# A change to a kernel

A Trainium2 kernel in Tile for eight cores. Each change is traced through the code before it is run; then its result is given, and at the end why.

## The reference

~~~python
import numpy as np
import jax
import jax.numpy as jnp
def _softmax(x, axis=-1):
    return jax.nn.softmax(x, axis=axis)
def _gelu(x):
    return jax.nn.gelu(x, approximate=True)
def _silu(x):
    return jax.nn.silu(x)
def _sigmoid(x):
    return jax.nn.sigmoid(x)
def _layernorm(x, axis=-1, eps=1e-05):
    m = jnp.mean(x, axis=axis, keepdims=True)
    v = jnp.var(x, axis=axis, keepdims=True)
    return (x - m) / jnp.sqrt(v + eps)
def _scatter_add(tgt, idx, src, axis=0):
    return tgt.at[idx].add(src)
def _segment_sum(src, seg, n):
    return jax.ops.segment_sum(src, seg, n)
kernel_name = 'mk_adj_preln_d2_adj_r2_1492f6'
def setup_float32(seed: int=0):
    np.random.seed(seed)
    _w = jnp.asarray
    def _rec_inputs():
        import jax
        import jax.numpy as jnp
        _gk = jax.random.key(0)
        x = -0.0005207 + 1.001 * jax.random.normal(jax.random.fold_in(_gk, 1), (8192, 128), jnp.float32)
        _a = jax.random.bernoulli(jax.random.fold_in(_gk, 2), 0.000244141, (8192, 8192))
        _a = jnp.logical_or(_a, jnp.swapaxes(_a, -1, -2))
        _a = jnp.logical_or(_a, jnp.eye(8192, dtype=bool))
        _af = _a.astype(jnp.float32)
        adj = _af
        return (x, adj)
    x, adj = _rec_inputs()
    def _L0_gnn_setup():
        import jax, jax.numpy as jnp
        import numpy as np
        NEG_INF = -9000000000000000.0
        ALPHA = 0.2
        key = jax.random.key(0)
        ks = jax.random.split(key, 8)
        N, F = (4096, 128)
        h = jax.random.normal(ks[0], (N, F), dtype=jnp.float32)
        adj = jax.random.randint(ks[1], (N, N), 0, 2).astype(jnp.float32)
        W = jax.random.normal(ks[2], (F, F), dtype=jnp.float32) * 0.05
        a = jax.random.normal(ks[3], (2 * F, 1), dtype=jnp.float32) * 0.05
        w_ih = jax.random.normal(ks[4], (3 * F, F), dtype=jnp.float32) * 0.05
        w_hh = jax.random.normal(ks[5], (3 * F, F), dtype=jnp.float32) * 0.05
        b_ih = jax.random.normal(ks[6], (3 * F,), dtype=jnp.float32) * 0.05
        b_hh = jax.random.normal(ks[7], (3 * F,), dtype=jnp.float32) * 0.05
        return {'h': h, 'adj': adj, 'W': W, 'a': a, 'w_ih': w_ih, 'w_hh': w_hh, 'b_ih': b_ih, 'b_hh': b_hh}
    _L0_gnn_all = _L0_gnn_setup()
    _L0_gnn_in = {k: v for k, v in _L0_gnn_all.items() if k in ('W', 'a', 'w_ih', 'w_hh', 'b_ih', 'b_hh')}
    del _L0_gnn_all
    def _L1_gnn_setup():
        import jax, jax.numpy as jnp
        import numpy as np
        N_NODES = 8192
        D_FEAT = 128
        key = jax.random.key(0)
        k1, k2, k3 = jax.random.split(key, 3)
        x = jax.random.normal(k1, (N_NODES, D_FEAT), dtype=jnp.float32)
        adj_matrix = jax.random.uniform(k2, (N_NODES, N_NODES), dtype=jnp.float32) / N_NODES
        W = jax.random.normal(k3, (D_FEAT, D_FEAT), dtype=jnp.float32) / np.sqrt(D_FEAT)
        b = jnp.zeros((D_FEAT,), dtype=jnp.float32)
        return {'x': x, 'adj_matrix': adj_matrix, 'W': W, 'b': b}
    _L1_gnn_all = _L1_gnn_setup()
    _L1_gnn_in = {k: v for k, v in _L1_gnn_all.items() if k in ('W', 'b')}
    del _L1_gnn_all
    return {'x': x, 'adj': adj, 'L0_gnn_W': _L0_gnn_in['W'], 'L0_gnn_a': _L0_gnn_in['a'], 'L0_gnn_w_ih': _L0_gnn_in['w_ih'], 'L0_gnn_w_hh': _L0_gnn_in['w_hh'], 'L0_gnn_b_ih': _L0_gnn_in['b_ih'], 'L0_gnn_b_hh': _L0_gnn_in['b_hh'], 'L1_gnn_W': _L1_gnn_in['W'], 'L1_gnn_b': _L1_gnn_in['b']}
def reference_float32(x, adj, L0_gnn_W, L0_gnn_a, L0_gnn_w_ih, L0_gnn_w_hh, L0_gnn_b_ih, L0_gnn_b_hh, L1_gnn_W, L1_gnn_b):
    import jax
    import jax.numpy as jnp
    def _L0_gnn_ref(h, adj, W, a, w_ih, w_hh, b_ih, b_hh):
        import jax, jax.numpy as jnp
        import numpy as np
        NEG_INF = -9000000000000000.0
        ALPHA = 0.2
        F_out = W.shape[1]
        Wh = h @ W
        src = Wh @ a[:F_out]
        dst = Wh @ a[F_out:]
        e = jax.nn.leaky_relu(src + dst.T, ALPHA)
        att = jnp.where(adj > 0, e, NEG_INF)
        att = jax.nn.softmax(att, axis=1)
        h_prime = att @ Wh
        gi = h_prime @ w_ih.T + b_ih
        gh = h @ w_hh.T + b_hh
        i_r, i_z, i_n = jnp.split(gi, 3, axis=1)
        h_r, h_z, h_n = jnp.split(gh, 3, axis=1)
        r = jax.nn.sigmoid(i_r + h_r)
        z = jax.nn.sigmoid(i_z + h_z)
        n = jnp.tanh(i_n + r * h_n)
        return (1.0 - z) * n + z * h
    def _L1_gnn_ref(x, adj_matrix, W, b):
        import jax, jax.numpy as jnp
        import numpy as np
        N_NODES = 8192
        D_FEAT = 128
        h = jnp.einsum('nd,ed->ne', x, W) + b
        return jnp.matmul(adj_matrix, h)
    h = jnp.maximum(_layernorm(x, axis=-1), 0.0)
    x = x + _L0_gnn_ref(h, adj, L0_gnn_W, L0_gnn_a, L0_gnn_w_ih, L0_gnn_w_hh, L0_gnn_b_ih, L0_gnn_b_hh)
    h = jnp.maximum(_layernorm(x, axis=-1), 0.0)
    x = x + _L1_gnn_ref(h, adj, L1_gnn_W, L1_gnn_b)
    return x
_drawn_inputs = setup_float32
def setup_float32(seed=0):
    import zlib
    import numpy as np
    out = dict(_drawn_inputs(seed))
    spreads = {'L1_gnn_b': (0.0, 0.1)}
    factors = {'L0_gnn_a': 8.0, 'L0_gnn_b_hh': 4.693}
    for name, (base, spread) in spreads.items():
        noise = np.random.default_rng([zlib.crc32(name.encode()), seed]).standard_normal(out[name].shape)
        drawn = base * np.exp(spread * noise) if base else spread * noise
        out[name] = jnp.asarray(drawn.astype(out[name].dtype))
    for name, factor in factors.items():
        out[name] = (out[name] * factor).astype(out[name].dtype)
    return out
def setup_inputs():
    return {k: jnp.asarray(v).astype(jnp.bfloat16) for k, v in setup_float32(0).items()}
def reference(**inputs):
    out = reference_float32(**{k: v.astype(jnp.float32) for k, v in inputs.items()})
    return jax.tree.map(lambda v: v.astype(jnp.bfloat16), out)
~~~

## The kernel

This version passes the check below.

~~~python
from concourse import mybir
import concourse.bass as bass
NC_ALL = ("core_a", "core_b", "hbm")
GROUPS = [list(range(8))]
A = mybir.AluOpType
F = mybir.ActivationFunctionType
BF = mybir.dt.bfloat16
F32 = mybir.dt.float32
I32 = mybir.dt.int32
ET = mybir.EngineType
AG = "R p f -> S p R f"
PW = 132
LIM = 36.0
LEAD = 4
SAFE = 9.8
EPS = 2.0 ** -100
BIG = 1e25
def input_shard_spec():
    return {"x": (NC_ALL, None), "adj": (NC_ALL, None)}
def kernel(tc, ins, outs):
    with tc.manual_schedule(engines={ET.PE, ET.Activation, ET.DVE, ET.Pool, ET.SP}):
        body(tc, ins, outs)
def body(tc, ins, outs):
    nc = tc.nc
    out = outs[0]
    V, S, P, G = nc.vector, nc.scalar, nc.tensor, nc.gpsimd
    adj = ins["adj"].rearrange("(h p t) c -> h p t c", h=2, p=128, t=4)
    with tc.sbuf_pool(name="cst", bufs=1) as cst, \
            tc.sbuf_pool(name="stg", bufs=3) as stg, \
            tc.sbuf_pool(name="wrk", bufs=1) as wrk, \
            tc.sbuf_pool(name="xp", bufs=4) as xp, \
            tc.sbuf_pool(name="mp", bufs=2) as mp, \
            tc.sbuf_pool(name="tp", bufs=1) as tpool, \
            tc.psum_pool(name="pt", bufs=2) as ppt, \
            tc.psum_pool(name="pa", bufs=2) as ppa, \
            tc.psum_pool(name="pm", bufs=2) as ppm:
        def misc(name):
            return ppm.tile([128, 512], F32, name=name, tag="misc")
        def bank(name):
            return ppa.tile([128, 512], F32, name=name, tag="scr")
        drow = nc.dram_tensor("drow", [1, 8192], F32)
        order = [(hj, R) for hj in range(2) for R in range(8)]
        chs, pTs, Ts, Xs = {}, {}, {}, {}
        def load(n):
            h, (hj, R) = n // 16, order[n % 16]
            if n < 6:
                ch = tpool.tile([128, 4, 512], BF, name=f"ch{n}", tag=f"T{16 + n}")
            else:
                ch = stg.tile([128, 4, 512], BF, name="ch")
            chs[n] = ch
            if n == 4:
                V.memset(ch[:, 0, 0:2], 0.0)
            c0 = R * 1024 + hj * 512
            nc.sync.dma_start(out=ch[:], in_=adj[h][:, :, c0:c0 + 512])
        def trans(n, tjs=(0, 1, 2, 3)):
            if n not in pTs:
                pTs[n] = ppt.tile([128, 4, 512], BF, name="pT")
            pT = pTs[n]
            for tj in tjs:
                for t in range(4):
                    P.transpose(pT[:, tj, t * 128:(t + 1) * 128], chs[n][:, t, tj:tj + 509:4], ident[:])
        def evac(n, sl=slice(0, 4), eng="act"):
            key = (n // 16, order[n % 16])
            if key not in Ts:
                Ts[key] = tpool.tile([128, 4, 512], BF, name=f"T{n}", tag=f"T{n}")
            if eng == "act":
                S.activation(Ts[key][:, sl, :], pTs[n][:, sl, :], F.Copy)
            else:
                V.tensor_scalar(out=Ts[key][:, sl, :].bitcast(I32), in0=pTs[n][:, sl, :].bitcast(I32), scalar1=0, scalar2=None, op0=A.bitwise_or)
        def front(n):
            if n < 32:
                trans(n)
                evac(n)
                if 9 <= n + 3 < 32:
                    load(n + 3)
        Ms = {}
        WHOLE = (15, 31)
        def mask(n):
            T = Ts[n // 16, order[n % 16]]
            M = tpool.tile([128, 4, 512], BF, name=f"M{n}", tag=f"T{24 + n}") if n < 6 else mp.tile([128, 4, 512], BF, name="M")
            V.tensor_scalar(out=M[:], in0=T[:], scalar1=0.0, scalar2=None, op0=A.is_gt)
            Ms[n] = M
        def weigh(n):
            h, (hj, R) = n // 16, order[n % 16]
            X = xp.tile([128, 4, 512], BF, name="X")
            Xs[n] = X
            if n not in Ms:
                mask(n)
            M = Ms[n]
            for tj in (2, 3, 0, 1):
                c = R * 4 + tj
                V.tensor_scalar(out=X[:, tj, :], in0=rho[:, h, :], scalar1=rall[:, hj, c:c + 1], scalar2=1.0, op0=A.mult, op1=A.max)
                if tj == 3 and n not in WHOLE:
                    G.tensor_tensor(out=X[:, 2:4, :], in0=X[:, 2:4, :], in1=M[:, 2:4, :], op=A.mult)
            if n + 1 < 32 and n + 1 not in Ms:
                mask(n + 1)
            w = 4 if n in WHOLE else 2
            V.tensor_tensor(out=X[:, 0:w, :], in0=X[:, 0:w, :], in1=M[:, 0:w, :], op=A.mult)
        accs = {}
        def mm(n, tjs):
            if not 0 <= n < 32:
                return
            h, (hj, R) = n // 16, order[n % 16]
            for tj in tjs:
                for t in range(4):
                    P.matmul(accs[h][t // 2][:, (t % 2) * PW:(t % 2) * PW + 129],
                             lhsT=Xs[n][:, tj, t * 128:(t + 1) * 128],
                             rhs=whv[hj][:, R, tj, 0:129],
                             start=(n % 16 == 0 and tj == 0 and t % 2 == 0), stop=(n % 16 == 15 and tj == 3),
                             skip_group_check=True)
        xt = cst.tile([128, 2, 4, 128], BF, name="xt")
        xv = ins["x"].rearrange("(h p t) d -> h p t d", h=2, p=128, t=4)
        nc.sync.dma_start(out=xt[:, 0], in_=xv[0])
        wnat0 = cst.tile([128, 128], BF, name="wnat0")
        wnat = tpool.tile([128, 8, 128], BF, name="wnat", tag="T30")
        nc.scalar.dma_start(out=wnat0[:], in_=ins["L0_gnn_W"][:, :])
        avec = cst.tile([128, 2], BF, name="avec")
        nc.scalar.dma_start(out=avec[:], in_=ins["L0_gnn_a"].rearrange("(k f) o -> f (k o)", k=2))
        nc.sync.dma_start(out=xt[:, 1], in_=xv[1])
        for n in range(4):
            load(n)
        idf = tpool.tile([128, 128], F32, name="idf", tag="T29")
        V.memset(idf[:], 0.0)
        G.affine_select(out=idf[:], in_=idf[:], pattern=[[-1, 128]], compare_op=A.not_equal, fill=1.0, base=0, channel_multiplier=1)
        nhalf = cst.tile([128, 8], F32, name="nhalf")
        V.memset(nhalf[:], -0.5)
        ones2 = cst.tile([2, 128], BF, name="ones2")
        V.memset(ones2[:], 1.0)
        bias = cst.tile([2, 512], BF, name="bias")
        V.memset(bias[:], 0.0)
        pays = [cst.tile([128, 4, PW], BF, name=f"pay{hj}") for hj in range(2)]
        for p in pays:
            V.memset(p[:, :, 129], 0.0)
        ones = cst.tile([128, 128], BF, name="ones")
        G.memset(ones[:], 1.0)
        total = cst.tile([128, 128], BF, name="total")
        hsum = cst.tile([128, 3], F32, name="hsum")
        usq = cst.tile([128, 4], BF, name="usq")
        lim = cst.tile([128, 2], F32, name="lim")
        flag = cst.tile([1, 1], I32, name="flag")
        junk = tpool.tile([128, 512], BF, name="junk", tag="T31")
        ident = cst.tile([128, 128], BF, name="ident")
        V.tensor_copy(ident[:], idf[:])
        b1row = cst.tile([1, 128], BF, name="b1row")
        whs = [cst.tile([128, 8, 4 * PW], BF, name=f"wh{hj}", tag=f"wh{hj}") for hj in range(2)]
        wh = [w[:] for w in whs]
        whv = [w[:].rearrange("p r (k f) -> p r k f", f=PW) for w in whs]
        def stats(src, ntile, pre):
            st = wrk.tile([128, ntile, 6], F32, name=pre + "st")
            for k in range(ntile):
                V.bn_stats(out=st[:, k, :], in_=src(k))
            return stats_b(st, ntile, pre)
        def stats_a(h):
            st = wrk.tile([128, 4, 6], F32, name=f"a{h}st")
            for k in range(4):
                V.bn_stats(out=st[:, k, :], in_=xt[:, h, k, :])
            return st, 4, f"a{h}"
        def stats_b(st, ntile, pre):
            mv = wrk.tile([128, ntile, 2], F32, name=pre + "mv")
            rs = wrk.tile([128, ntile], F32, name=pre + "rs")
            for k in range(ntile):
                V.bn_aggr(out=mv[:, k, :], in_=st[:, k, :])
            V.tensor_scalar(out=rs[:], in0=mv[:, :, 1], scalar1=1e-5, scalar2=None, op0=A.add)
            G.tensor_tensor(out=rs[:], in0=rs[:], in1=nhalf[:, 0:ntile], op=A.pow)
            return mv, rs
        xf = xt[:].rearrange("p h t d -> p (h t) d")
        hn = cst.tile([128, 8, 128], BF, name="hn")
        hT = cst.tile([128, 8, 128], BF, name="hT")
        wT = cst.tile([128, 8, 128], BF, name="wT")
        wmat = cst.tile([128, 130], BF, name="wmat")
        wsb = cst.tile([128, 128], BF, name="wsb")
        rho = cst.tile([128, 2, 512], BF, name="rho")
        rall = cst.tile([128, 2, 32], F32, name="rall")
        dl = cst.tile([128, 2, 4], F32, name="dl")
        def norm(h, mv, rs, ts=(0, 1, 2, 3)):
            for t in ts:
                V.tensor_scalar(out=hn[:, 4 * h + t, :], in0=xf[:, 4 * h + t, :], scalar1=mv[:, t, 0:1], scalar2=rs[:, t:t + 1], op0=A.subtract, op1=A.mult)
        def flip(h):
            flip_pe(h)
            flip_dve(h)
        pxs = {}
        def flip_dve(h):
            V.tensor_scalar(out=hT[:, 4 * h:4 * h + 4, :], in0=pxs[h], scalar1=0.0, scalar2=None, op0=A.max)
        def flip_pe(h):
            px = misc("px")
            pv = px[:, 0:256].bitcast(BF).rearrange("p (k i) -> p k i", k=4)
            for t in range(4):
                P.transpose(pv[:, t, :], hn[:, 4 * h + t, :], ident[:])
            pxs[h] = pv
        def project(hj, mid=lambda: None):
            pay = pays[hj]
            pwh = [bank("pwh") for _ in range(2)]
            for t in range(4):
                P.matmul(pwh[t // 2][:, (t % 2) * 130:(t % 2) * 130 + 130], lhsT=hT[:, 4 * hj + t, :], rhs=wmat[:], start=t % 2 == 0, stop=True, skip_group_check=True)
            if hj == 0:
                P.matmul(pwh[0][:, 300:304], lhsT=ones[:], rhs=usq[:], start=False, stop=True, skip_group_check=True)
            mid()
            vs = [w[:, 0:260].rearrange("p (k f) -> p k f", f=130) for w in pwh]
            pv = pay[:].rearrange("p (b k) f -> p b k f", b=2)
            dv = dl[:, hj, :].rearrange("p (b k) -> p b k", b=2)
            for b in range(2):
                V.tensor_scalar(out=dv[:, b, :], in0=vs[b][:, :, 129], scalar1=-LIM, scalar2=LIM, op0=A.max, op1=A.min)
            S.activation(dl[:, hj, :], dl[:, hj, :], F.Exp, scale=0.2)
            for b in range(2):
                V.tensor_copy(pv[:, b, :, 130], vs[b][:, :, 129])
            for b in range(2):
                V.tensor_tensor(out=pv[:, b, :, 131], in0=vs[b][:, :, 129], in1=pv[:, b, :, 130], op=A.subtract)
            V.tensor_copy(pay[:, :, 128], dl[:, hj, :])
            for b in range(2):
                V.tensor_tensor(out=pv[:, b, :, 0:128], in0=vs[b][:, :, 0:128], in1=dv[:, b, :].unsqueeze(2).to_broadcast([128, 2, 128]), op=A.mult)
            if hj == 0:
                V.tensor_reduce(out=lim[:, 1:2], in_=pwh[0][:, 300:304], op=A.max, axis=mybir.AxisListType.X)
                V.tensor_scalar(out=lim[:, 0:1], in0=lim[:, 1:2], scalar1=SAFE, scalar2=3.2e12, op0=A.is_le, op1=A.mult)
                V.tensor_scalar(out=flag[:], in0=lim[0:1, 1:2], scalar1=SAFE, scalar2=None, op0=A.is_gt)
        def add_up(hj):
            S.activation(junk[:].rearrange("p (k f) -> p k f", k=4), hT[:, 4 * hj:4 * hj + 4, :], F.Copy, accum_out=hsum[:, hj:hj + 1])
            if hj == 1:
                S.activation(pays[1][:, 0, 129:130], hsum[:, 1:2], F.Identity, bias=hsum[:, 0:1])
        def rows(h):
            pr = misc("pr")
            P.matmul(pr[:], lhsT=wsb[:], rhs=hT[:, 4 * h:4 * h + 4, :], start=True, stop=True)
            S.activation(rho[:, h, :], pr[:], F.Exp, scale=0.8)
        def bound(h):
            V.tensor_scalar(out=rho[:, h, :], in0=rho[:, h, :], scalar1=lim[:, 0:1], scalar2=None, op0=A.min)
        def cols(hj):
            whc = wh[hj].rearrange("p r (k f) -> p (r k) f", f=PW)
            V.tensor_tensor(out=rall[:, hj, :], in0=whc[:, :, 130], in1=whc[:, :, 131], op=A.add)
            V.tensor_scalar(out=rall[:, hj, :], in0=rall[:, hj, :], scalar1=-LIM, scalar2=LIM, op0=A.max, op1=A.min)
            S.activation(rall[:, hj, :], rall[:, hj, :], F.Exp, scale=0.8)
        warm = misc("warm")
        for _ in range(36):
            P.matmul(warm[:, 0:128], lhsT=ident[:], rhs=ident[:], start=True, stop=True)
        def send(cc, hj):
            inc = cc.remote_dma_broadcast_einops(wh[hj], pays[hj][:].rearrange("p k f -> p (k f)"), remote_sem=cc.sems[hj], repeat=AG)
            cc.wait_inc(cc.sems[hj], inc, acquire=[wh[hj]])
        with tc.collective(replica_groups=GROUPS, shared_outs=wh, sems=2) as cc:
            pw = misc("pw")
            pwv = pw[:].bitcast(BF).rearrange("p (k i) -> p k i", k=8)
            P.transpose(pwv[:, 0, :], wnat0[:], ident[:])
            S.copy(wT[:, 0, :], pwv[:, 0, :])
            stt0 = stats_a(0)
            mv0, rs0 = stats_b(*stt0)
            V.tensor_copy(wmat[:, 0:128], wnat0[:])
            pwa = misc("pwa")
            P.matmul(pwa[:, 0:2], lhsT=wT[:, 0, :], rhs=avec[:], start=True, stop=True)
            S.copy(wmat[:, 128:130], pwa[:, 0:2])
            for k in range(2):
                S.activation(usq[:, 2 * k:2 * k + 2], wmat[:, 128:130], F.Relu, scale=1.0 - 2.0 * k)
            G.tensor_tensor(out=usq[:], in0=usq[:], in1=usq[:], op=A.mult)
            S.copy(wsb[:], pwa[:, 0:1].to_broadcast([128, 128]))
            stt1 = stats_a(1)
            norm(0, mv0, rs0)
            lo, hi = slice(0, 2), slice(2, 4)
            flip_pe(0)
            trans(0, (0, 1))
            evac(0, lo)
            mv1, rs1 = stats_b(*stt1)
            flip_dve(0)
            project(0, lambda: norm(1, mv1, rs1, (0, 1)))
            send(cc, 0)
            rows(0)
            add_up(0)
            trans(0, (2, 3))
            for n in range(4, 9):
                load(n)
            bound(0)
            norm(1, mv1, rs1, (2, 3))
            evac(0, hi, "dve")
            flip_pe(1)
            flip_dve(1)
            trans(1, (0, 1))
            evac(1, lo)
            add_up(1)
            project(1)
            send(cc, 1)
        trans(1, (2, 3))
        evac(1, hi)
        mask(0)
        cols(0)
        trans(2)
        evac(2)
        front(3)
        b_ih = ins["L0_gnn_b_ih"].rearrange("(o n) -> o n", o=1)
        b_hh = ins["L0_gnn_b_hh"].rearrange("(o n) -> o n", o=1)
        w1T = wT[:, 1, :]
        wihT = wT[:, 2:5, :].rearrange("p g e -> p (g e)")
        whhT = wT[:, 5:8, :].rearrange("p g e -> p (g e)")
        b1b = cst.tile([128, 128], F32, name="b1b")
        def late_loads():
            nc.sync.dma_start(out=wnat[:, 1, :], in_=ins["L1_gnn_W"][:, :])
            nc.sync.dma_start(out=wnat[:, 2:5, :], in_=ins["L0_gnn_w_ih"].rearrange("(g e) f -> e g f", g=3))
            nc.sync.dma_start(out=wnat[:, 5:8, :], in_=ins["L0_gnn_w_hh"].rearrange("(g e) f -> e g f", g=3))
            nc.sync.dma_start(out=bias[0:1, 0:384], in_=b_ih)
            nc.sync.dma_start(out=bias[1:2, 0:256], in_=b_hh[:, 0:256])
            nc.sync.dma_start(out=bias[1:2, 384:512], in_=b_hh[:, 256:384])
            nc.sync.dma_start(out=b1row[:], in_=ins["L1_gnn_b"].rearrange("(o n) -> o n", o=1))
        def late_weights():
            pw = misc("pw2")
            pwv = pw[:].bitcast(BF).rearrange("p (k i) -> p k i", k=8)
            for k in range(1, 8):
                P.transpose(pwv[:, k, :], wnat[:, k, :], ident[:])
            S.copy(wT[:, 1:8, :], pwv[:, 1:8, :])
            pb1 = misc("pb1")
            P.matmul(pb1[:, 0:128], lhsT=ones2[0:1, :], rhs=b1row[:], start=True, stop=True)
            S.copy(b1b[:], pb1[:, 0:128])
        h2all = {}
        st8 = {}
        def t_norm(h):
            acc = accs[h]
            rden = wrk.tile([128, 2, 2], F32, name="rden")
            hp = wrk.tile([128, 4, 128], BF, name="hp")
            for b in range(2):
                av = acc[b][:, 0:2 * PW].rearrange("p (t f) -> p t f", f=PW)
                V.reciprocal(rden[:, b, :], av[:, :, 128])
                V.tensor_tensor(out=hp[:, 2 * b:2 * b + 2, :], in0=av[:, :, 0:128], in1=rden[:, b, :].unsqueeze(2).to_broadcast([128, 2, 128]), op=A.mult)
            st8["hp"] = hp
            st8["hpT"] = wrk.tile([128, 4, 128], BF, name="hpT")
            st8["gT"] = wrk.tile([128, 4, 128], BF, name="gT")
            for b in range(2):
                st8["rz", b] = wrk.tile([128, 2, 256], BF, name=f"rz{b}")
                st8["q", b] = wrk.tile([128, 2, 128], F32, name=f"q{b}")
                st8["n", b] = wrk.tile([128, 2, 128], BF, name=f"n{b}")
                st8["g", b] = wrk.tile([128, 2, 128], BF, name=f"g{b}")
                st8["h2", b] = wrk.tile([128, 2, 128], BF, name=f"h2_{b}")
        def t_hpT(h, b):
            if ("php", h) not in st8:
                php = bank("php")
                st8["php", h] = php[:, 0:256].bitcast(BF).rearrange("p (k i) -> p k i", k=4)
            phv = st8["php", h]
            for t in (2 * b, 2 * b + 1):
                P.transpose(phv[:, t, :], st8["hp"][:, t, :], ident[:])
            S.copy(st8["hpT"][:, 2 * b:2 * b + 2, :], phv[:, 2 * b:2 * b + 2, :])
        def t_gates_pre(h, o, k):
            P.matmul(o, lhsT=ones2[:], rhs=bias[:], start=True, stop=False, skip_group_check=True)
            P.matmul(o[:, 0:256], lhsT=hT[:, 4 * h + k, :], rhs=whhT[:, 0:256], start=False, stop=False, skip_group_check=True)
            P.matmul(o[:, 384:512], lhsT=hT[:, 4 * h + k, :], rhs=whhT[:, 256:384], start=False, stop=False, skip_group_check=True)
        def t_gates(o, k):
            P.matmul(o[:, 0:384], lhsT=st8["hpT"][:, k, :], rhs=wihT, start=False, stop=True, skip_group_check=True)
        def t_sig(pg, b, sl):
            S.activation(st8["rz", b][:, sl, :], pg[:, :, 0:256], F.Sigmoid)
        def t_q(pg, b, sl):
            q = st8["q", b]
            V.tensor_tensor(out=q[:, sl, :], in0=st8["rz", b][:, sl, 0:128], in1=pg[:, :, 384:512], op=A.mult)
            V.tensor_tensor(out=q[:, sl, :], in0=q[:, sl, :], in1=pg[:, :, 256:384], op=A.add)
        def t_tanh(b):
            S.activation(st8["n", b][:], st8["q", b][:], F.Tanh)
        def t_w(h, b, E=V):
            k0 = 4 * h + 2 * b
            e, xs = st8["g", b], xf[:, k0:k0 + 2, :]
            E.tensor_tensor(out=e[:], in0=st8["rz", b][:, :, 128:256], in1=hn[:, k0:k0 + 2, :], op=A.mult)
            E.tensor_tensor(out=xs, in0=xs, in1=e[:], op=A.add)
        def t_x1(h, b):
            k0 = 4 * h + 2 * b
            e, xs = st8["g", b], xf[:, k0:k0 + 2, :]
            V.scalar_tensor_tensor(out=e[:], in0=st8["rz", b][:, :, 128:256], scalar=1.0, in1=st8["n", b][:], op0=A.subtract, op1=A.mult)
            V.tensor_tensor(out=xs, in0=xs, in1=e[:], op=A.subtract)
            mv, st8["rs", b] = stats(lambda i: xs[:, i, :], 2, f"b{b}")
            for i in range(2):
                V.tensor_scalar(out=e[:, i, :], in0=xs[:, i, :], scalar1=mv[:, i, 0:1], scalar2=None, op0=A.subtract)
        def t_gT(h, b):
            if ("pgt", h) not in st8:
                pgt = bank("pgt")
                st8["pgt", h] = pgt[:, 0:256].bitcast(BF).rearrange("p (k i) -> p k i", k=4)
            pgv = st8["pgt", h]
            for i in range(2):
                P.transpose(pgv[:, 2 * b + i, :], st8["g", b][:, i, :], ident[:])
            S.activation(st8["gT"][:, 2 * b:2 * b + 2, :], pgv[:, 2 * b:2 * b + 2, :], F.Relu)
        def t_h2_pe(h, b, ph2=None):
            if ph2 is None:
                ph2 = bank("ph2")
            st8["ph2", b] = ph2
            for i in range(2):
                P.matmul(ph2[:, i * 128:(i + 1) * 128], lhsT=st8["gT"][:, 2 * b + i, :], rhs=w1T, start=True, stop=True)
        def t_h2_out(h, b, cc):
            t_h2_dve(b)
            t_h2_send(h, b, cc)
        def t_h2_dve(b):
            h2, ph2 = st8["h2", b], st8["ph2", b]
            for i in range(2):
                V.scalar_tensor_tensor(out=h2[:, i, :], in0=ph2[:, i * 128:(i + 1) * 128], scalar=st8["rs", b][:, i:i + 1], in1=b1b[:], op0=A.mult, op1=A.add)
        def t_h2_send(h, b, cc):
            h2 = st8["h2", b]
            inc = cc.remote_dma_broadcast_einops(h2all[h, b], h2[:].rearrange("p t f -> p (t f)"), remote_sem=cc.sems[b], repeat=AG)
            cc.wait_inc(cc.sems[b], inc, acquire=[h2all[h, b]])
        def spread_tail():
            one = slice(0, 1), slice(1, 2)
            pg = {}
            def gates(b):
                for i in range(2):
                    pg[b, i] = bank("pg")[:].rearrange("p (o f) -> p o f", o=1)
                    t_gates_pre(0, pg[b, i][:, 0, :], 2 * b + i)
                    t_gates(pg[b, i][:, 0, :], 2 * b + i)
                    t_sig(pg[b, i], b, one[i])
            t_norm(0)
            yield
            t_hpT(0, 0)
            t_hpT(0, 1)
            yield
            yield
            gates(0)
            yield
            for i in range(2):
                t_q(pg[0, i], 0, one[i])
            yield
            t_tanh(0)
            gates(1)
            yield
            t_w(0, 0)
            t_x1(0, 0)
            for i in range(2):
                t_q(pg[1, i], 1, one[i])
            yield
            t_gT(0, 0)
            t_tanh(1)
            yield
            t_w(0, 1)
            t_x1(0, 1)
            yield
            t_h2_pe(0, 0)
            t_gT(0, 1)
            yield
            t_h2_dve(0)
            yield
            t_h2_pe(0, 1)
            yield
            t_h2_dve(1)
            yield
        def first_send():
            ha0 = cst.tile([128, 2, 8, 256], BF, name="ha0", tag="wh0")
            for b in range(2):
                h2all[0, b] = ha0[:, b]
            with tc.collective(replica_groups=GROUPS, shared_outs=[h2all[0, 0], h2all[0, 1]], sems=2) as cc:
                for b in range(2):
                    t_h2_send(0, b, cc)
        def last_pre(pg):
            pg[0] = ppt.tile([128, 2, 512], F32, name="pg0", tag="pT")
            pg1 = ppt.tile([128, 2, 512], F32, name="pg1", tag="pT")
            pg[1] = [pg1[:, i, :] for i in range(2)]
            for i in range(2):
                t_gates_pre(1, pg[0][:, i, :], i)
            for i in range(2):
                t_gates_pre(1, pg[1][i], 2 + i)
        def last_tail(pg, cc):
            t_norm(1)
            scr = [misc(f"scr{i}") for i in range(2)]
            st8["php", 1] = scr[0][:, 0:256].bitcast(BF).rearrange("p (k i) -> p k i", k=4)
            st8["pgt", 1] = scr[0][:, 256:512].bitcast(BF).rearrange("p (k i) -> p k i", k=4)
            some_l1(1)
            t_hpT(1, 0)
            t_hpT(1, 1)
            some_l1(1)
            for i in range(2):
                t_gates(pg[0][:, i, :], i)
            t_sig(pg[0], 0, slice(0, 2))
            t_w(1, 0, G)
            for i in range(2):
                t_gates(pg[1][i], 2 + i)
                t_sig(pg[1][i].rearrange("p (o f) -> p o f", o=1), 1, slice(i, i + 1))
            t_w(1, 1, G)
            some_l1(7)
            t_q(pg[0], 0, slice(0, 2))
            t_tanh(0)
            for i in range(2):
                t_q(pg[1][i].rearrange("p (o f) -> p o f", o=1), 1, slice(i, i + 1))
            t_tanh(1)
            t_x1(1, 0)
            t_gT(1, 0)
            t_x1(1, 1)
            some_l1(2)
            t_h2_pe(1, 0, scr[1][:, 0:256])
            t_h2_out(1, 0, cc)
            some_l1(1)
            t_gT(1, 1)
            some_l1(1)
            t_h2_pe(1, 1, scr[1][:, 256:512])
            t_h2_out(1, 1, cc)
        inis = []
        def make_inis():
            V.tensor_reduce(out=hsum[:, 2:3], in_=whv[1][:, :, 0, 129], op=A.add, axis=mybir.AxisListType.X)
            S.activation(total[:], hsum[:, 2:3].to_broadcast([128, 128]), F.Copy, scale=EPS)
            for h in range(2):
                inis.append(cst.tile([128, 4, PW], BF, name=f"ini{h}", tag=f"pay{h}"))
                G.memset(inis[h][:, :, 0:128], 0.0)
                G.memset(inis[h][:, :, 128], 8192 * EPS)
        def use_inis(h):
            for t in range(4):
                o = accs[h][t // 2][:, (t % 2) * PW:(t % 2) * PW + 129]
                P.matmul(o[:, 0:128], lhsT=total[:], rhs=wmat[:, 0:128], start=False, stop=False, skip_group_check=True)
                P.matmul(o, lhsT=ident[:], rhs=inis[h][:, t, 0:129], start=False, stop=False, skip_group_check=True)
        def guarded():
            def scratch(tag, shape, dt):
                return tpool.tile(shape, dt, name=f"slow{tag}", tag=f"T{tag}")
            E, pen, db = [scratch(k, [128, 1024], F32) for k in (15, 16, 17)]
            Ax, Pm = [scratch(k, [128, 1024], BF) for k in (18, 19)]
            Pt, res = [scratch(k, [128, 8, 128], BF) for k in (21, 22)]
            small = scratch(23, [128, 160], F32)
            z0, z1 = misc("z0"), misc("z1")
            iv = small[:, 0:64].rearrange("p (a c) -> p a c", a=2)
            ds = small[:, 64:128].rearrange("p (a c) -> p a c", a=2)
            ss, part = small[:, 128:136], small[:, 136:144]
            top, low, rd = small[:, 144:145], small[:, 145:146], small[:, 146:147]
            for hj in range(2):
                whc = wh[hj].rearrange("p r (k f) -> p (r k) f", f=PW)
                V.tensor_tensor(out=ds[:, hj, :], in0=whc[:, :, 130], in1=whc[:, :, 131], op=A.add)
                V.tensor_scalar(out=iv[:, hj, :], in0=ds[:, hj, :], scalar1=-LIM, scalar2=LIM, op0=A.max, op1=A.min)
                S.activation(iv[:, hj, :], iv[:, hj, :], F.Exp, scale=-0.2)
                nc.sync.dma_start(out=drow[0].rearrange("(r a p k) -> a p r k", r=8, a=2, p=128, k=4)[hj], in_=ds[:, hj, :].rearrange("p (r k) -> p r k", k=4))
            for k in range(8):
                P.matmul(z0[:, 2 * k:2 * k + 2], lhsT=hT[:, k, :], rhs=wmat[:, 128:130], start=k == 0, stop=True, skip_group_check=True)
            V.tensor_copy(ss, z0[:, 0:16:2])
            zt = z0[:].bitcast(BF).rearrange("p (c i) -> p c i", c=8)
            adjr = ins["adj"].rearrange("(h p t) c -> p h t c", h=2, p=128, t=4)
            def scores(h, t, R):
                nc.sync.dma_start(out=Ax[:], in_=adjr[:, bass.ds(h, 1), bass.ds(t, 1), bass.ds(R * 1024, 1024)])
                nc.sync.dma_start(out=db[:], in_=drow[0:1, bass.ds(R * 1024, 1024)].to_broadcast([128, 1024]))
                V.tensor_scalar(out=E[:], in0=db[:], scalar1=ss[:, bass.ds(4 * h + t, 1)], scalar2=None, op0=A.add)
                V.scalar_tensor_tensor(out=E[:], in0=E[:], scalar=0.2, in1=E[:], op0=A.mult, op1=A.max)
                V.tensor_scalar(out=pen[:], in0=Ax[:], scalar1=0.0, scalar2=-9e15, op0=A.is_le, op1=A.mult)
                V.tensor_tensor(out=E[:], in0=E[:], in1=pen[:], op=A.add)
            with tc.For_i(0, 2) as h:
                with tc.For_i(0, 4) as t:
                    with tc.For_i(0, 8) as R:
                        scores(h, t, R)
                        V.tensor_reduce(out=part[:, bass.ds(R, 1)], in_=E[:], op=A.max, axis=mybir.AxisListType.X)
                    V.tensor_reduce(out=top, in_=part, op=A.max, axis=mybir.AxisListType.X)
                    V.tensor_scalar(out=low, in0=top, scalar1=-1.0, scalar2=None, op0=A.mult)
                    V.memset(Pt[:], 0.0)
                    P.matmul(z1[:, 0:129], lhsT=Pt[:, 0, :], rhs=wh[0][:, 0, 0:129], start=True, stop=False, skip_group_check=True)
                    with tc.For_i(0, 8) as R:
                        scores(h, t, R)
                        S.activation(Pm[:], E[:], F.Exp, bias=low)
                        for hj in range(2):
                            for tj in range(4):
                                P.transpose(zt[:, 4 * hj + tj, :], Pm[:, hj * 512 + tj:hj * 512 + tj + 509:4], ident[:])
                            V.tensor_tensor(out=Pt[:, 4 * hj:4 * hj + 4, :], in0=zt[:, 4 * hj:4 * hj + 4, :], in1=iv[:, hj, bass.ds(4 * R, 4)].unsqueeze(2).to_broadcast([128, 4, 128]), op=A.mult)
                        for hj in range(2):
                            for tj in range(4):
                                P.matmul(z1[:, 0:129], lhsT=Pt[:, 4 * hj + tj, :], rhs=wh[hj][:, bass.ds(R, 1), tj * PW:tj * PW + 129], start=False, stop=(hj + tj == 4), skip_group_check=True)
                    V.reciprocal(rd, z1[:, 128:129])
                    V.tensor_scalar(out=rd, in0=rd, scalar1=BIG, scalar2=None, op0=A.mult)
                    V.tensor_scalar(out=res[:, bass.ds(4 * h + t, 1), :].rearrange("p o f -> p (o f)"), in0=z1[:, 0:128], scalar1=rd, scalar2=None, op0=A.mult)
            for h in range(2):
                V.tensor_copy(inis[h][:, :, 0:128], res[:, 4 * h:4 * h + 4, :])
                V.memset(inis[h][:, :, 128], BIG)
        L1 = {}
        def l1(p, ih, R, ts=(0, 1, 2, 3)):
            hj, b = p
            for i in range(2):
                for t in ts:
                    P.matmul(L1[ih][:, t * 128:(t + 1) * 128],
                             lhsT=Ts[ih, (hj, R)][:, 2 * b + i, t * 128:(t + 1) * 128],
                             rhs=h2all[hj, b][:, R, i * 128:(i + 1) * 128],
                             start=(p == (0, 0) and R == 0 and i == 0 and t == 0),
                             stop=(p == (1, 1) and R == 7 and i == 1),
                             skip_group_check=True)
        early = [((0, b), ih, R) for b in range(2) for R in range(8) for ih in range(2)]
        def some_l1(k):
            for _ in range(k):
                if early:
                    l1(*early.pop(0))
        tail0 = None
        pg = {}
        fronts, nxt = {}, LEAD
        for n in range(32):
            cnt = 2 if n in (5, 10) else 1
            fronts[n] = range(nxt, min(nxt + cnt, 32))
            nxt += cnt
        fill = {28: 2, 29: 2, 30: 2}
        for n in range(32):
            if n == 0:
                accs[0] = [bank(f"acc0{b}") for b in range(2)]
            if n == 16:
                accs[1] = [misc(f"acc1{b}") for b in range(2)]
            for k in fronts.get(n, ()):
                front(k)
            weigh(n)
            if n == 17:
                tail0 = spread_tail()
            if tail0 is not None:
                next(tail0, None)
            if n == 4:
                cols(1)
            if n == 6:
                V.tensor_scalar(out=hn[:], in0=hn[:], scalar1=0.0, scalar2=None, op0=A.max)
            if n == 8:
                unsafe = nc.values_load(flag[0:1, 0:1], engines=[ET.PE, ET.Activation, ET.DVE, ET.SP, ET.Pool], min_val=0, max_val=1)
            if n == 10:
                late_loads()
            if n == 2:
                rows(1)
            if n == 12:
                S.activation(dl[:, 0, 0:1], dl[:, 0, 0:1], F.Sigmoid)
            if n == 14:
                late_weights()
            if n == 5:
                bound(1)
            if n == 16:
                mm(14, (2, 3))
                mm(15, (0, 1, 2, 3))
            elif n == 17:
                mm(16, (0, 1))
            else:
                mm(n - 2, (2, 3))
                mm(n - 1, (0, 1))
            if tail0 is not None:
                next(tail0, None)
            if n == 9:
                make_inis()
                with tc.If(unsafe > 0):
                    guarded()
            if n in (12, 21):
                use_inis(n // 16)
            if n == 25:
                first_send()
            if n == 28:
                last_pre(pg)
            if n == 24:
                for ih in range(2):
                    L1[ih] = bank(f"l1acc{ih}")
            some_l1(fill.get(n, 0))
        mm(30, (2, 3))
        for b in range(2):
            h2all[1, b] = xp.tile([128, 8, 256], BF, name=f"ha1{b}", tag="X")[:]
        with tc.collective(replica_groups=GROUPS, shared_outs=[h2all[1, 0], h2all[1, 1]], sems=2) as cc:
            mm(31, (0, 1, 2, 3))
            last_tail(pg, cc)
        some_l1(99)
        pieces = [(0, 0, 2), (0, 2, 2), (1, 0, 2), (1, 2, 1), (1, 3, 1)]
        ov = out.rearrange("(r h p t) f -> h p r t f", r=8, h=2, p=128, t=4)
        obs = [cst.tile([128, 512], BF, name=f"ob{ih}", tag=f"pay{ih}") for ih in range(2)]
        views = []
        for k, (ih, t0, nt) in enumerate(pieces):
            pool, tag = (stg, "ch") if k < 3 else (mp, "M")
            views.append(pool.tile([128, 8, nt * 128], BF, name=f"every{k}", tag=tag)[:])
        for R in range(8):
            l1((1, 0), 0, R)
        with tc.collective(replica_groups=GROUPS, shared_outs=views, sems=len(pieces)) as cc:
            for k, (ih, t0, nt) in enumerate(pieces):
                if k == 2:
                    for R in range(8):
                        l1((1, 0), 1, R)
                for R in range(8):
                    l1((1, 1), ih, R, range(t0, t0 + nt))
                ob = obs[ih][:, 128 * t0:128 * (t0 + nt)]
                k0 = 4 * ih + t0
                V.tensor_tensor(out=ob, in0=L1[ih][:, 128 * t0:128 * (t0 + nt)], in1=xf[:, k0:k0 + nt, :].rearrange("p k f -> p (k f)"), op=A.add)
                inc = cc.remote_dma_broadcast_einops(views[k], ob, remote_sem=cc.sems[k], repeat=AG)
                cc.wait_inc(cc.sems[k], inc, acquire=[views[k]])
        for k, (ih, t0, nt) in enumerate(pieces):
            nc.sync.dma_start(out=ov[ih][:, :, t0:t0 + nt, :], in_=views[k].rearrange("p r (t f) -> p r t f", t=nt))
~~~

## The check

Each version is built for the chip and then run in the instruction-level simulator with its race detector on. The run must end, and the outputs must be finite and agree with the reference within bounds. A version can fail by a data race, a semaphore race, a deadlock, NaN or inf, wrong values, a read of memory that it has not written, or a refusal by the build. The simulator fills memory that was never written with NaN and refuses most reads of bytes that still belong to an earlier tile. Tile gives a tile its slot at its first write; tiles of one tag take their slots in the order in which the code first writes them, while other ready work may be reordered; a deadlock over slots is found when the kernel is built.

## Change 1, to the kernel above

~~~diff
--- before.py
+++ after.py
@@ -78,7 +78,7 @@
         def mask(n):
             T = Ts[n // 16, order[n % 16]]
             M = tpool.tile([128, 4, 512], BF, name=f"M{n}", tag=f"T{24 + n}") if n < 6 else mp.tile([128, 4, 512], BF, name="M")
-            V.tensor_scalar(out=M[:], in0=T[:], scalar1=0.0, scalar2=None, op0=A.is_gt)
+            V.tensor_scalar(out=M[:], in0=T[:], scalar1=5.0, scalar2=None, op0=A.is_gt)
             Ms[n] = M
         def weigh(n):
             h, (hj, R) = n // 16, order[n % 16]
@@ -515,7 +515,7 @@
                 nc.sync.dma_start(out=db[:], in_=drow[0:1, bass.ds(R * 1024, 1024)].to_broadcast([128, 1024]))
                 V.tensor_scalar(out=E[:], in0=db[:], scalar1=ss[:, bass.ds(4 * h + t, 1)], scalar2=None, op0=A.add)
                 V.scalar_tensor_tensor(out=E[:], in0=E[:], scalar=0.2, in1=E[:], op0=A.mult, op1=A.max)
-                V.tensor_scalar(out=pen[:], in0=Ax[:], scalar1=0.0, scalar2=-9e15, op0=A.is_le, op1=A.mult)
+                V.tensor_scalar(out=pen[:], in0=Ax[:], scalar1=5.0, scalar2=-9e15, op0=A.is_le, op1=A.mult)
                 V.tensor_tensor(out=E[:], in0=E[:], in1=pen[:], op=A.add)
             with tc.For_i(0, 2) as h:
                 with tc.For_i(0, 4) as t:
~~~

### Trace

1. The diff, in order.
 - Hunk 1, `mask`: the immediate of the `is_gt` that fills `M` goes from 0.0 to 5.0. It touches tile `M` (tags `T24`..`T29` or `M`) and reads `T`. Shapes, dtypes, engine and tags stay.
 - Hunk 2, `scores` in `guarded`: the immediate of `is_le` on `Ax`, which fills `pen`, goes from 0.0 to 5.0. Buffers are unchanged.

2. Structure. Both instructions keep operands, tile and engine; only an fp32 immediate differs. No slot, bank, wait or semaphore moves, and the two-op `tensor_scalar` still takes constants as scalars, legal on VectorE. Timing and ordering are therefore those of the kernel before; this closes B, C, D, G and H as new faults.

3. Which values does the mask see? `adj` is `_a.astype(jnp.float32)` of a boolean array, then bf16, so every element is 0.0 or 1.0. `load` copies it, `trans` transposes it, and `evac` copies it (Copy, or a bitwise or with 0). So `T` holds only 0 and 1. Old `is_gt` 0.0 gave M = T. New `is_gt` 5.0 gives M = 0 everywhere: at n=0 (h=0, R=0), at n=15 (hj=1, R=7), and at n=31.

4. `weigh(n)`: X[:, tj, :] = max(rho*rall, 1), then multiplied by M. For n not in `WHOLE`, GpSimd multiplies columns 2:4 and VectorE 0:2; for 15 and 31, VectorE multiplies all four. Could 0 times X be NaN? `rall` is at most exp(0.8*36), about 3.2e12, and `bound` caps `rho` at 3.2e12 (or at 0 when the limit is unsafe), so X is at most about 1e25, finite in bf16. So X becomes 0 for every n.

5. `mm`: every matmul into `accs[h]` adds 0. The first (n%16==0, tj=0, even t) has `start`, so the bank's bits are cleared and zeros are written; later ones add zeros. Columns 0..128 of each of the four groups hold 0.

6. Is the denominator then 0, giving inf from `V.reciprocal`? `use_inis(0)` runs at n=12 and `use_inis(1)` at n=21. It adds `total` times `wmat`, with `total` = EPS * sum of h, and through `ident` the `inis` column 128 = 8192*2^-100 = 2^-87. That is a normal fp32 number, and bf16 holds it. The reciprocal is 2^87, finite. The numerator is EPS*(sum h)W, so hp = (sum h)W/8192, the mean of Wh over all nodes. The NaN suspicion closes on `G.memset(inis[h][:, :, 128], 8192 * EPS)`.

7. Is that value right? The reference masks with `adj > 0`, and `_a` includes `jnp.eye`, so every row has itself plus about four neighbours. The reference h_prime is a softmax over about five rows of Wh; the kernel gives every row the same uniform mean over 8192. The uniform result fits only a row with no entry set, not even its own, and there is none.

8. Size. h = relu of a normed row has mean about 0.4 and deviation 0.58; W has deviation 0.05 over 128 features. The common part of h_prime is about 0.23, and the row-specific part, lost here, about 0.33/sqrt(2 to 3) = 0.2. Through `w_ih` this shifts gate inputs by about 0.2*0.05*11.3 = 0.11, n by nearly that, and x1 by roughly 0.05. The second layer carries it: h2 shifts by about 0.035, and the sum over five neighbours gives about 0.08. Together near 0.1 on outputs of size 2 to 3: several percent, systematic on every row, well above bf16 rounding of about 0.3%. The check's exact bound is not printed.

9. Does the second layer also lose its adjacency? `l1` uses `Ts` directly, not `Ms`, so that product stays right and the error remains moderate.

10. Hunk 2: `pen` becomes -9e15 for 0 and 1 alike. It matters only if `unsafe` is 1. W times a has entries near 0.05*11.3*0.4 = 0.23, so a one-sided sum of squares is about 3.3, below SAFE 9.8; the branch is probably skipped. If taken, all scores sit near -9e15 and weights are near uniform, so it would not restore neighbours either.

11. Weighing: no ordering, space or NaN fault follows. Certain on every schedule is an attention that ignores the graph, finite and off by several percent. The open point is only whether the bound is that tight; the forecast is wrong values.

Verdict before the run: it gives wrong values (chance of passing: 12 in 100).

### Result

The version gave wrong values.

~~~text
AssertionError: relative error 3.844645e-02 > 2e-2
assert 0.03844645427761932 < 0.02
~~~

## Why change 1 failed

Another version passed the same check. Against the failing version (the hunks that bear on the fault; 3 others are left out):

~~~diff
--- before.py
+++ after.py
@@ -78,7 +78,7 @@
         def mask(n):
             T = Ts[n // 16, order[n % 16]]
             M = tpool.tile([128, 4, 512], BF, name=f"M{n}", tag=f"T{24 + n}") if n < 6 else mp.tile([128, 4, 512], BF, name="M")
-            V.tensor_scalar(out=M[:], in0=T[:], scalar1=5.0, scalar2=None, op0=A.is_gt)
+            V.tensor_scalar(out=M[:], in0=T[:], scalar1=0.0, scalar2=None, op0=A.is_gt)
             Ms[n] = M
         def weigh(n):
             h, (hj, R) = n // 16, order[n % 16]
@@ -515,7 +528,7 @@
                 nc.sync.dma_start(out=db[:], in_=drow[0:1, bass.ds(R * 1024, 1024)].to_broadcast([128, 1024]))
                 V.tensor_scalar(out=E[:], in0=db[:], scalar1=ss[:, bass.ds(4 * h + t, 1)], scalar2=None, op0=A.add)
                 V.scalar_tensor_tensor(out=E[:], in0=E[:], scalar=0.2, in1=E[:], op0=A.mult, op1=A.max)
-                V.tensor_scalar(out=pen[:], in0=Ax[:], scalar1=5.0, scalar2=-9e15, op0=A.is_le, op1=A.mult)
+                V.tensor_scalar(out=pen[:], in0=Ax[:], scalar1=0.0, scalar2=-9e15, op0=A.is_le, op1=A.mult)
                 V.tensor_tensor(out=E[:], in0=E[:], in1=pen[:], op=A.add)
             with tc.For_i(0, 2) as h:
                 with tc.For_i(0, 4) as t:
~~~

Hunk 1 of the change set `mask` to `scalar1=5.0` with `op0=A.is_gt`. The setup builds `adj` from booleans, so after `load`, `trans` and `evac` the tile `T` holds only 0 and 1. Neither exceeds 5, so every `M` is zero. `weigh` multiplies `X` by `M`, so each `mm` adds zeros to `accs`.

What remains in the accumulators comes from `use_inis`: `total` times `wmat`, and `8192 * EPS` = 2^-87 in column 128. `V.reciprocal` stays finite, and `t_norm` gives every row the mean of Wh over all 8192 nodes instead of a softmax over its own few neighbours. The values are finite but wrong, and the message reports 3.84e-2 against 2e-2. No run isolates the share of each stage.

The rule comes from the reference: `att = jnp.where(adj > 0, e, NEG_INF)`. In the repair, `scalar1=0.0` in `mask` makes `M` equal `T` again and cures the fault. The matching `0.0` in `scores` restores the same test in `guarded`; by the input estimate that branch is probably skipped, though no printed run shows it.

A chip would be harmed too: the code's arithmetic alone gives the uniform attention, with no ordering involved.

The trace in hindsight. The forecast was right. Steps 3 to 7 decided it: `M` is zero everywhere, the sums are zero, and `use_inis` leaves a finite uniform mean. The recounts hold: 8192 * 2^-100 = 2^-87, exp(28.8) is about 3.2e12, and its square about 1e25.

Step 8 is an estimate whose "several percent" fits the reported 3.84e-2; the result settles its open doubt about the bound, 2e-2. Step 10's "probably skipped" also rests on an estimate, and the result does not settle it. Either path gives uniform attention: near 9e15 the fp32 spacing is about 5e8, so the scores vanish.

To carry over. When a change alters a comparison threshold on a mask, check it against the values the setup can produce, then follow an all-zero mask to whatever fallback term stands in the accumulator, since that term can hide the loss behind finite values.
